# A change to a kernel

A Trainium2 kernel in raw Bass. Each change is traced through the code before it is run; then its result is given, and at the end why.

## The inputs

From the reference program:

~~~python
kernel_name = 'mk_sandwich_d1_jaxref_r4_d56d23'
~~~

The reference program's inputs, by name, type and shape:

~~~text
L0_attn_x: float32 [4, 1024, 512]
L0_attn_Wq: float32 [512, 512]
L0_attn_Wk: float32 [512, 128]
L0_attn_Wv: float32 [512, 128]
L0_attn_Wo: float32 [512, 512]
L0_ffn_gate_w: float32 [64, 512]
L0_ffn_gate_up_proj: float32 [64, 512, 384]
L0_ffn_down_proj: float32 [64, 192, 512]
L0_ffn_shared_gate_w: float32 [384, 512]
L0_ffn_shared_up_w: float32 [384, 512]
L0_ffn_shared_down_w: float32 [512, 384]
~~~

## The kernel

This version passes the check below. Parts that the changes do not touch are left out, as marked.

~~~python
import numpy as np
import concourse.bass as bass
from concourse import mybir
from contextlib import ExitStack
NB, S, D = 4, 1024, 512
H, KVH, HD = 32, 8, 16
REP = H // KVH
P = 128
TT = S // P
NT = NB * TT
DC = D // P
NROT = H + KVH
NQK = NROT * HD
NQKV = NQK + KVH * HD
E, TOPK, CAP = 64, 6, 128
I, SI = 192, 384
IH = I // 2
SIC = SI // P
ROW = D + E + 1
TOKCOL = D + E
# ... lines 21 to 45 stand in the diff
DIAG = [kt * P >= qh * HALF for qh, kt, _ in PUNITS]
# ... lines 47 to 79 stand in the diff
EARLY_BANK = {}
# ... lines 81 to 87 stand in the diff
        def sb(name, shape, dt, where=ctx):
# ... lines 89 to 99 stand in the diff
        gw_sb = sb("gw_sb", [P, DC, E], f32, att)
        shgu_sb = sb("shgu_sb", [P, DC, 2 * SI], f32, att)
# ... lines 102 to 120 stand in the diff
        xin = [sb(f"xin{k}", [P, D], f32, att) for k in range(2)]
        xn = [sb(f"xn{k}", [P, D], f32, att) for k in range(2)]
        st6 = sb("st6", [P, 2, 6], f32, att)
        mv = sb("mv", [P, 2, 2], f32, att)
# ... lines 125 to 138 stand in the diff
        wa.close()
        qa.close()
        wa = ExitStack()
        xres = [sb(f"xres{k}", [P, D], f32, wa) for k in range(2)]
        rden = sb("rden", [P, H], f32, wa)
        an = [sb(f"an{k}", [P, H, HD], f32, wa) for k in range(2)]
        anT = sb("anT", [P, DC, P], f32, wa)
        un = sb("un", [P, D], f32, wa)
        x1 = [sb(f"x1{k}", [P, D], f32, wa) for k in range(2)]
        x2 = [sb(f"x2{k}", [P, ROW], f32, wa) for k in range(4)]
        x2T = sb("x2T", [P, DC, P], f32, wa)
        sgm = sb("sgm", [P, SI], f32, wa)
        hid = sb("hid", [P, SI], f32, wa)
        hidT = sb("hidT", [P, SIC, P], f32, wa)
        ysh = [sb(f"ysh{k}", [P, D], f32, wa) for k in range(2)]
        onehot = sb("onehot", [P, TOPK, E], f32, wa)
        ohpos = sb("ohpos", [P, TOPK, E], f32, wa)
        top8 = sb("top8", [P, 8], f32, wa)
        idx8 = sb("idx8", [P, 8], u32, wa)
        idxf = sb("idxf", [P, TOPK], f32, wa)
# ... lines 159 to 171 left out
        last = ExitStack()
# ... lines 173 to 199 left out
        weights_in = sem("weights_in")
        late_weights_in = sem("late_weights_in")
        disp_blank = sem("disp_blank")
        acc_blank = sem("acc_blank")
        x_in = [sem(f"x_in{k}") for k in range(2)]
# ... lines 205 to 212 stand in the diff
        max_rows = [sem(f"max_rows{k}") for k in range(2)]
        st_done, exp_done, masked = sem("st_done"), sem("exp_done"), sem("masked")
# ... lines 215 to 225 left out
        dn_done, ysh_ready = sem("dn_done"), sem("ysh_ready")
# ... lines 227 to 244 left out
        def end_phase(eng, b, phase):
            eng.drain().then_inc(phase_end, 1)
            wait_apart(eng, phase_end, (b * PHASES + phase + 1) * ENGINES)
        def end_late_phase(eng, k):
            eng.drain().then_inc(phase_end, 1)
# ... lines 250 to 256 left out
        def _(sp):
            for k in range(2):
                sp.dma_start(xin[k][:], x_t[k]).then_inc(x_in[k], 16)
            sp.dma_start(ropec_sb[:], rope_c.rearrange("(t p) c -> p t c", p=P)).then_inc(weights_in, 16)
            sp.dma_start(ropes_sb[:], rope_s.rearrange("(t p) c -> p t c", p=P)).then_inc(weights_in, 16)
            sp.dma_start(wqkv_sb[:], w_qkv.rearrange("(c p) n -> p c n", p=P)).then_inc(weights_in, 16)
            def load_x(b, t):
                sp.dma_start(xin[t % 2][:], x_t[bass.ds(TT * b + t, 1)].squeeze(0)).then_inc(x_in[t % 2], 16)
            with sp.Fori(0, NB) as b:
                for t in range(2, TT):
                    sp.wait_ge(xn_ready, TT * b + t - 1)
                    load_x(b, t)
                def rows(g, half):
# ... lines 270 to 277 stand in the diff
                def clear(g):
                    sp.dma_start(acc2_t[bass.ds(TT * b + g, 1)].squeeze(0), blank[:, 0:D]).then_inc(acc_blank, 16)
                    with sp.If(b < 1):
                        sp.dma_start(blank_rows[bass.ds(g, 1)].squeeze(0),
                                     blank[:].unsqueeze(1).broadcast_to((P, E // KVH, ROW))).then_inc(disp_blank, 16)
# ... lines 283 to 294 left out
                for s in range(TT + 3):
                    if s < TT:
                        if s >= 2:
                            sp.wait_ge(x1_ready, TT * b + s - 1)
                        sp.dma_start(xres[s % 2][:], x_t[bass.ds(TT * b + s, 1)].squeeze(0)).then_inc(xres_in[s % 2], 16)
                    t = s - 1
                    if 0 <= t < TT:
                        sp.wait_ge(x1_ready, TT * b + t + 1)
                        sp.dma_start(x1_t[bass.ds(TT * b + t, 1)].squeeze(0), x1[t % 2][:]).then_inc(x1_out[t % 2], 16)
                    t = s - 3
                    if 0 <= t < TT:
                        sp.wait_ge(ysh_ready, TT * b + t + 1)
                        sp.dma_start(acc_t[bass.ds(TT * b + t, 1)].squeeze(0), ysh[t % 2][:]).then_inc(ysh_out[t % 2], 16)
# ... lines 308 to 312 left out
            def load_weights(e, k):
                sp.dma_start(gu_sb[k][:], w_gu[bass.ds(e, 1)].squeeze(0).rearrange("(c p) n -> p c n", p=P)).then_inc(ew_in[k], 16)
                sp.dma_start(dn_sb[k][:], w_dn[bass.ds(e, 1)].squeeze(0).rearrange("(c p) n -> p c n", p=IH)).then_inc(ew_in[k], 16)
            def load_rows(e, k):
                sp.dma_start(gx[k][:], disp_d[bass.ds(CAP * e, CAP)]).then_inc(gx_in[k], 16)
            def load_x1(i):
                sp.dma_start(x1_all[:, bass.ds(XT * i, XT), :],
                             x1_t[bass.ds(XT * i, XT)].rearrange("n p d -> p n d")).then_inc(x1_back, 16)
# ... lines 321 to 347 left out
            for k in range(FB):
                sp.wait_ge(f_out[k], 16 * ((fin - 1 - k) // FB + 1))
# ... lines 350 to 356 stand in the diff
            with pe.Fori(0, NB) as b:
                def x_transpose(t):
# ... lines 359 to 365 left out
                def qkv_chunk(t, c):
# ... lines 367 to 373 left out
                    last = pe.matmul(acc[:, 512:NQKV], xT[t % 2][:, c, :], wqkv_sb[:, c, 512:NQKV],
                                     start=c == 0, stop=c == DC - 1)
                    if c == DC - 1:
                        last.then_inc(qkv_done, 1)
                def stack_transpose(t, j):
# ... lines 379 to 407 stand in the diff
                    elif before_it:
# ... lines 409 to 439 stand in the diff
                    owner = {}
# ... lines 441 to 462 stand in the diff
                        pe.wait_ge(exp_done, 2 * NP * gg + 2 * i + 2)
                        if DIAG[i]:
                            pe.wait_ge(masked, NDIAG * gg + sum(DIAG[:i + 1]))
                        if i == 0:
                            pe.wait_ge(v_ready, gg + 1)
                            pe.wait_ge(pv_copied, 2 * gg + 1)
                        if i == HALF1:
                            pe.wait_ge(pv_copied, 2 * gg + 2)
                        for h in range(REP):
                            last = pe.matmul(ps[32 * h:32 * h + 32, 6, c0:HALF], v_ones[:, kt, :],
                                             pr[i % SLOTS][:, h, 0:HALF - c0], start=kt == 0,
                                             stop=kt == QPH * (qh + 1) - 1)
                        last.then_inc(pv_done, 1)
# ... lines 476 to 490 stand in the diff
                        if i == T1_STEP and not with_next:
                            pe.wait_ge(sc_reduced, NU * (gg + 1))
                            max_transpose(g, 1, BANK_OF["second"])
                        if i >= LAG:
                            outputs(i - LAG)
                    for k in range(LAG - 1):
# ... lines 497 to 505 stand in the diff
                    t = s - 1
                    if 0 <= t < TT:
# ... lines 508 to 642 left out
        def _(act):
            act.wait_ge(const_ready, 1)
            for rows_past in (acc_d, acc2_d):
                act.dma_start(rows_past[T:T + CAP], blank[:, 0:D]).then_inc(acc_blank, 16)
            act.drain().then_inc(pv_copied, 1)
            for k in range(2):
# ... lines 649 to 671 stand in the diff
                        act.wait_ge(rows_sent, b + 1)
                        for k in range(2):
# ... lines 674 to 682 left out
                            act.dma_start(shdn_sb[:], sh_dn.rearrange("(c p) n -> p c n", p=P)).then_inc(late_weights_in, 16)
                    if s >= 2:
# ... lines 685 to 698 stand in the diff
                    act.wait_ge(pv_done, NP * gg + (HALF1 if half == 0 else NP))
                    act.activation(raw[:, bass.ds(g, 1), half * HALF:(half + 1) * HALF].squeeze(1),
                                   ps[:, 6, :], ACT.Copy).then_inc(pv_copied, 1)
                def group(g, with_next):
                    gg = KVH * b + g
                    for i, (qh, kt, c0) in enumerate(PUNITS):
                        for pair in range(2):
                            act.wait_ge(st_done, 2 * NP * gg + 2 * i + pair + 1)
                            if i >= SLOTS and pair == 0:
# ... lines 708 to 714 stand in the diff
                            copy_outputs(g, 0)
                        if i == T0_STEP and with_next:
                            copy_maxT(g + 1, 0, BANK_OF["first"])
                    copy_outputs(g, 1)
                with act.Fori(0, KVH - 1) as g:
# ... lines 720 to 722 left out
                for s in range(TT + 3):
                    t = s - 1
                    if 0 <= t < TT:
# ... lines 726 to 728 left out
                        act.activation(anT[:].rearrange("p c j -> p (c j)"), ps[:, 2, :], ACT.Copy).then_inc(anT_copied, 1)
                    t = s - 2
                    if 0 <= t < TT:
# ... lines 732 to 734 left out
                        act.activation(x2T[:].rearrange("p c j -> p (c j)"), ps[:, 7, :], ACT.Copy).then_inc(x2T_copied, 1)
                    t = s - 3
                    if 0 <= t < TT:
# ... lines 738 to 740 left out
                        act.activation(hidT[:].rearrange("p c j -> p (c j)"), ps[:, 2, 0:SI], ACT.Copy).then_inc(hidT_copied, 1)
# ... lines 742 to 751 left out
                    if 0 <= t < TT:
# ... lines 753 to 756 left out
                        act.activation(ysh[t % 2][:], ps[:, 3, :], ACT.Copy).then_inc(ysh_ready, 1)
                end_phase(act, b, 2)
            end_late_phase(act, 0)
            def copy_rowsT(e, k):
                act.wait_ge(gxt_done, e + 1)
                act.activation(gxT[k % 2][:].rearrange("p c j -> p (c j)"), ps[:, 0, :], ACT.Copy).then_inc(gxT_copied, 1)
# ... lines 763 to 771 left out
            def hiddenT(e, k):
                act.wait_ge(eht_done, e + 1)
                act.activation(ehT[k % 2][:].rearrange("p c j -> p (c j)"), ps[0:IH, 3, 0:2 * P], ACT.Copy).then_inc(ehT_copied, 1)
# ... lines 775 to 784 left out
            end_late_phase(act, 1)
        @block.vector
# ... lines 787 to 795 stand in the diff
                dve.wait_ge(x_in[k], 16 * ((TT // 2) * b + t // 2 + 1))
                dve.bn_stats(st6[:, k, :], xin[k][:])
                dve.drain()
                dve.bn_aggr(mv[:, k, :], st6[:, k, :])
                dve.drain()
                dve.tensor_scalar(vr[:, k:k + 1], mv[:, k, 1:2], EPS, None, ALU.add).then_inc(var_ready, 1)
            def normalise(b, t):
# ... lines 803 to 807 left out
                dve.tensor_scalar(xn[k][:], xin[k][:], mv[:, k, 0:1], rstd[:, k:k + 1],
                                  ALU.subtract, ALU.mult).then_inc(xn_ready, 1)
# ... lines 810 to 815 stand in the diff
                    k = t % 2
                    dve.wait_ge(qkv_done, n + 1)
                    acc = ps[:, 2 * k:2 * k + 2, :].rearrange("p a n -> p (a n)")
                    qk = acc[:, 0:NQK].rearrange("p (h d) -> p h d", d=HD)
                    qk2 = acc[:, 0:NQK].rearrange("p (h d two) -> p h d two", d=HD // 2, two=2)
# ... lines 821 to 823 left out
                    rb2 = rot_b[:].rearrange("p h (d two) -> p h d two", two=2)
                    dve.tensor_tensor(rot_a[:], qk, cos, ALU.mult)
                    dve.tensor_tensor(rb2[:, :, :, 0], qk2[:, :, :, 1], sn, ALU.mult)
                    dve.tensor_tensor(rb2[:, :, :, 1], qk2[:, :, :, 0], sp_, ALU.mult)
                    dve.tensor_copy(v_all[:, t, :, :], acc[:, NQK:NQKV].rearrange("p (h d) -> p h d", d=HD)).then_inc(qkv_read, 1)
# ... lines 829 to 858 stand in the diff
                    gg = KVH * b + g
                    dve.drain()
                    m = rmax[:, 16 * half:16 * half + 16]
                    if half == 1:
                        dve.tensor_tensor(m, m, rmax[:, 32:48], ALU.max)
# ... lines 864 to 872 stand in the diff
                        normalise(b, s + 1)
# ... lines 874 to 877 left out
                    for k in range(NU):
                        if EARLY_STEP[EARLY[k]] == s:
# ... lines 880 to 887 stand in the diff
                    for u in range(NU):
                        reduce_unit(g, u, BANK_OF[u], u)
                        if u == NU0 - 1:
# ... lines 891 to 895 left out
                def layer_stats(src, t, j, inc):
                    dve.bn_stats(cst6[:, j, :], src)
                    dve.drain()
                    dve.bn_aggr(cmv[:, j, :], cst6[:, j, :])
                    dve.drain()
                    dve.tensor_scalar(cvr[:, j:j + 1], cmv[:, j, 1:2], EPS, None, ALU.add).then_inc(inc, 1)
                for s in range(TT + 3):
                    t = s
                    if t < TT:
# ... lines 905 to 908 left out
                        dve.drain()
                        if t >= 2:
                            dve.wait_ge(t1_done, n - 1)
                        dve.tensor_tensor(an[t % 2][:], rows[:, :, 0:HD],
                                          rden[:].unsqueeze(2).broadcast_to((P, H, HD)), ALU.mult).then_inc(an_ready, 1)
                    t = s - 3
                    if 0 <= t < TT:
# ... lines 916 to 919 left out
                        dve.drain()
                        dve.tensor_reduce(posk[:], ohpos[:], AX, ALU.add)
                        dve.drain()
                        dve.tensor_scalar(over[:], posk[:], float(CAP), float(E * CAP), ALU.is_ge, ALU.mult)
                        dve.scalar_tensor_tensor(slotf[:], idxf[:], float(CAP), posk[:], ALU.mult, ALU.add)
                        dve.drain()
                        dve.tensor_tensor(slot_i[:, t % 4, :], slotf[:], over[:], ALU.add).then_inc(slot_ready, 1)
                    t = s - 1
                    if 0 <= t < TT:
# ... lines 929 to 934 left out
                        dve.tensor_scalar(un[:], ps[:, 3, :], cmv[:, 0, 0:1], crs[:, 0:1],
                                          ALU.subtract, ALU.mult).then_inc(un_ready, 1)
                    t = s - 2
                    if 0 <= t < TT:
# ... lines 939 to 942 left out
                        dve.tensor_reduce(nmax[:], ps[:, 6, 0:E], AX, ALU.max, negate=True).then_inc(nmax_ready, 1)
# ... lines 944 to 993 left out
            def gated(e, k):
                dve.wait_ge(esg_ready, e + 1)
                gu = ps[:, 1 + k % 2, :]
                dve.tensor_tensor(eh[k % 2][:], gu[:, I:2 * I], esg[:], ALU.mult).then_inc(eh_ready, 1)
            def scaled_at(i, k, first=False):
# ... lines 999 to 1003 left out
                dve.tensor_scalar(eo[k][:], ps[:, 4 + k % 2, :], gx[k][:, bass.ds(D + e, 1)], None,
                                  ALU.mult).then_inc(eo_ready, 1)
# ... lines 1006 to 1024 left out
            def f_stats(j):
# ... lines 1026 to 1029 left out
                dve.drain()
                for f in range(FT):
                    dve.bn_stats(fst[:, k, f, :], fb[:, f, :])
                dve.drain()
                for f in range(FT):
                    dve.bn_aggr(fmv[:, k, f, :], fst[:, k, f, :])
                dve.drain()
                dve.tensor_scalar(fvr[:, k, :], fmv[:, k, :, 1], EPS, None, ALU.add).then_inc(fvar_ready, 1)
            f_stats(0)
            for j in range(fin):
# ... lines 1040 to 1043 left out
                for f in range(FT):
                    last = dve.tensor_scalar(fy[j % FB][:, f, :], fy[j % FB][:, f, :], fmv[:, k, f, 0:1], frs[:, k, f:f + 1],
                                             ALU.subtract, ALU.mult)
# ... lines 1047 to 1056 stand in the diff
            pool.memset(blank[:], 0.0)
# ... lines 1058 to 1068 stand in the diff
            pool.drain().then_inc(const_ready, 1)
            def power(b, t):
                n = TT * b + t
                k = t % 2
                pool.wait_ge(var_ready, n + 1)
                pool.tensor_tensor(rstd[:, k:k + 1], vr[:, k:k + 1], minus_half[:, 0:1], ALU.pow).then_inc(rstd_ready, 1)
# ... lines 1075 to 1094 stand in the diff
                def copy_v(g):
                    pool.tensor_copy(v_ones[:, :, 0:HD], v_all[:, :, bass.ds(g, 1), :].squeeze(2)).then_inc(v_ready, 1)
                def group(g, with_next):
                    gg = KVH * b + g
                    d = 0
                    for i, (qh, kt, c0) in enumerate(PUNITS):
                        if DIAG[i]:
                            wait_apart(pool, exp_done, 2 * NP * gg + 2 * i + 2)
                            tile = pr[i % SLOTS][:, :, 0:P]
                            pool.affine_select(out=tile, in_=tile, compare_op=ALU.is_ge, fill=0.0, base=0,
                                               pattern=[[0, REP], [1, P]], channel_multiplier=-1).then_inc(masked, 1)
                            d += 1
                    if with_next:
                        wait_apart(pool, pv_done, NP * (gg + 1))
                        copy_v(g + 1)
# ... lines 1110 to 1114 left out
                pool.wait_ge(disp_blank, 16 * KVH)
                for s in range(TT + 3):
                    t = s - 1
                    if 0 <= t < TT:
# ... lines 1119 to 1127 left out
                        pool.tensor_tensor(x1[k][:], un[:], xres[k][:], ALU.add).then_inc(x1_ready, 1)
# ... lines 1129 to 1182 left out
def rope_tables():
    half = HD // 2
# ... lines 1185 to 1216 left out
~~~

## The check

Each version is built for the chip and then run in the instruction-level simulator with its race detector on. The run must end, and the outputs must be finite and agree with the reference within bounds. A version can fail by a data race, a semaphore race, a deadlock, NaN or inf, wrong values, a read of memory that it has not written, or a refusal by the build. The simulator fills memory that was never written with NaN and refuses most reads of bytes that still belong to an earlier tile. The race detector takes semaphore waits and drains, with what follows from them, as order. Queue order serves between TensorE's matmuls and transposes, except in the row-tile case below; on another engine it does not order a compute instruction's write after an earlier compute instruction's read, whatever the distance. It also counts as data races, when nothing orders them, two engines on one PSUM bank and 32-partition quadrant, reads included; two matmuls from different row tiles of one tiling mode into one bank and quadrant; and two Pool instructions in which different Q7 cores both read or both write the same 16 partitions, the cores being counted from each operand's start partition. A wait on an engine's compute instruction covers its earlier compute instructions. Most reads of SBUF or PSUM bytes last written under another tensor's name are refused, padding included.

## Change 1, to the kernel above

~~~diff
--- before.py
+++ after.py
@@ -21,25 +21,32 @@
 T = NB * S
 EPS = 1e-5
 NEG = -3.0e38
-PIECES = 6
-QROWS = PIECES * HD
-BROWS = QROWS + 2
+SROWS = 3 * HD
+BROWS = SROWS + 2
+ROWT = 64
 HALF = 512
 QPH = HALF // P
+ONE = 2.0 ** 15
+LEAST = 2.0 ** -100
+SCALE_BITS = float(256 << 23)
+UNSCALE = HD ** -0.5 / 16.0
 def score_units():
     first, second = [], []
     for half, out in ((0, first), (1, second)):
         for kh in range(half + 1):
             for q in range(QPH * half, QPH * (half + 1)):
                 w = min(HALF, (q + 1) * P - HALF * kh)
-                n = {128: 4, 256: 2, 384: 1, 512: 1}[w]
-                for h in range(0, REP, n):
-                    out.append((half, q, kh, w, tuple(range(h, h + n))))
+                if 2 * w <= HALF:
+                    out += [(half, q, kh, w, (parity, parity + 2)) for parity in range(2)]
+                else:
+                    out += [(half, q, kh, w, (h,)) for h in range(REP)]
     return first, second
 FIRST, SECOND = score_units()
 UNITS = FIRST + SECOND
 NU = len(UNITS)
 NU0 = len(FIRST)
+PAIRS = [(u, u + 1) for u in range(0, NU, 2)]
+NPAIR = len(PAIRS)
 PUNITS = [(qh, kt, max(0, kt * P - qh * HALF)) for qh in range(2) for kt in range(QPH * (qh + 1))]
 NP = len(PUNITS)
 HALF1 = QPH
@@ -47,33 +54,39 @@
 NDIAG = sum(DIAG)
 SLOTS = 4
 LAG = 2
-TAIL = 2
+TAIL = 1
 def spread():
-    cost = [len(u[4]) * (u[3] + (P if u[1] // QPH == u[2] else 0)) for u in UNITS]
-    total, work = sum(cost[:NU - TAIL]), sum(HALF - c + P for _, _, c in PUNITS)
-    out, done, spent, u = [], 0, 0, 0
+    cost = []
+    for u, _ in PAIRS:
+        half, q, kh, w, heads = UNITS[u]
+        cost.append(len(heads) * (w + (P if q // QPH == kh else 0)))
+    total, work = sum(cost[:NPAIR - TAIL]), sum(HALF - c + P for _, _, c in PUNITS)
+    out, done, spent, k = [], 0, 0, 0
     for _, _, c in PUNITS:
         two = []
         for part in range(2):
             done += (HALF - c + P) / 2
             n = 0
-            while u < NU - TAIL and spent + cost[u] / 2 <= total * done / work + 1:
-                spent += cost[u]
-                u += 1
+            while k < NPAIR - TAIL and spent + cost[k] / 2 <= total * done / work + 1:
+                spent += cost[k]
+                k += 1
                 n += 1
             two.append(n)
         out.append(two)
-    out[-1][1] += NU - TAIL - u
+    out[-1][1] += NPAIR - TAIL - k
     return out
 SPREAD = spread()
 T1_STEP = 1
-T0_UNIT = NU0 + 7
-ORDER = list(range(NU))
-ORDER.insert(T0_UNIT, "first")
+T0_PAIR = NU0 // 2 + 4
+ORDER = list(PAIRS)
+ORDER.insert(T0_PAIR, "first")
 ORDER.insert(sum(map(sum, SPREAD[:T1_STEP + 1])), "second")
-T0_STEP = next(i for i in range(NP) if sum(map(sum, SPREAD[:i + 1])) >= T0_UNIT)
+T0_STEP = next(i for i in range(NP) if sum(map(sum, SPREAD[:i + 1])) >= T0_PAIR)
 BANKS = (0, 1, 7)
-BANK_OF = {item: BANKS[k % 3] for k, item in enumerate(ORDER)}
+BANK_OF = {}
+for _item in ORDER:
+    for _u in (_item if isinstance(_item, tuple) else (_item,)):
+        BANK_OF[_u] = BANKS[len(BANK_OF) % 3]
 EARLY = sorted(range(NU), key=lambda u: UNITS[u][1])
 EARLY_STEP = {u: min(UNITS[u][1] + 4, TT + 1) for u in EARLY}
 LATE_Q = 6
@@ -81,7 +94,8 @@
 for _k, _u in enumerate(EARLY):
     EARLY_BANK[_u] = 7 if UNITS[_u][1] < LATE_Q else BANKS[_k % 3]
 def program(nc, x, w_qkv, w_o, gate_w, w_gu, w_dn, sh_gu, sh_dn, rope_c, rope_s, out, x1_d, acc_d, acc2_d, disp_d):
-    f32, bf16, i32, u32 = mybir.dt.float32, mybir.dt.bfloat16, mybir.dt.int32, mybir.dt.uint32
+    f32, bf16, f16 = mybir.dt.float32, mybir.dt.bfloat16, mybir.dt.float16
+    i32, u32 = mybir.dt.int32, mybir.dt.uint32
     ALU, AX, ACT = mybir.AluOpType, mybir.AxisListType.X, mybir.ActivationFunctionType
     ctx = ExitStack()
     with ctx:
@@ -89,11 +103,11 @@
             return where.enter_context(nc.sbuf_tensor(name, shape, dt))
         def sem(name):
             return ctx.enter_context(nc.semaphore(name))
-        id_b = sb("id_b", [P, P], bf16)
         id_f = sb("id_f", [P, P], f32)
         minus_half = sb("minus_half", [P, TT], f32)
+        id_h = sb("id_h", [P, P], f16)
         ps = ctx.enter_context(nc.psum_tensor("ps", [P, 8, 512], f32))
-        psb = [ps[:, k, :].bitcast(bf16) for k in range(8)]
+        psh = [ps[:, k, :].bitcast(f16) for k in range(8)]
         att = ExitStack()
         wqkv_sb = sb("wqkv_sb", [P, DC, NQKV], f32, att)
         wo_sb = sb("wo_sb", [P, DC, D], f32, att)
@@ -102,19 +116,28 @@
         shdn_sb = sb("shdn_sb", [P, SIC, D], f32, att)
         ropec_sb = sb("ropec_sb", [P, TT, HD], f32, att)
         ropes_sb = sb("ropes_sb", [P, TT, HD], f32, att)
-        causal = sb("causal", [P, P], bf16, att)
+        sel = sb("sel", [P, 2, P], bf16, att)
+        above = sb("above", [P, P + ROWT], bf16, att)
+        wmax = sb("wmax", [P, 2], f32, att)
+        wtop = sb("wtop", [2, 1], f32, att)
+        wdiag = sb("wdiag", [2, 2], f32, att)
+        wpow = sb("wpow", [P, 2], f32, att)
+        wscale = sb("wscale", [P, 2], f32, att)
+        unscale = sb("unscale", [P, 1], f32, att)
+        stk_q = [sb(f"stk_q{k}", [P, H, 4, HD], f16, att) for k in range(2)]
+        stk_k = [sb(f"stk_k{k}", [P, KVH, 2, 4, HD], f16, att) for k in range(2)]
         before = sb("before", [P, P], bf16, att)
         ones_b = sb("ones_b", [P, P], bf16, att)
         iota_e = sb("iota_e", [P, E], f32, att)
         blank = sb("blank", [P, ROW], f32, att)
         tok = sb("tok", [P, 1], f32, att)
-        kT = sb("kT", [P, KVH, S], bf16, att)
+        kT = sb("kT", [P, KVH, S], f16, att)
         v_all = sb("v_all", [P, TT, KVH, HD], f32, att)
         v_ones = sb("v_ones", [P, TT, 32], f32, att)
         raw = sb("raw", [P, KVH, S], f32, att)
         rmax = sb("rmax", [P, 48], f32, att)
-        mb = [sb(f"mb{k}", [P, 32], bf16, att) for k in range(2)]
-        mT = [sb(f"mT{k}", [32, P], bf16, att) for k in range(2)]
+        mb = [sb(f"mb{k}", [P, 32], f16, att) for k in range(2)]
+        mT = [sb(f"mT{k}", [32, P], f16, att) for k in range(2)]
         taken = sb("taken", [P, E], bf16, att)
         pick = sb("pick", [P, E], bf16, att)
         slot_i = sb("slot_i", [P, 4, TOPK], i32, att)
@@ -125,14 +148,12 @@
         vr = sb("vr", [P, 2], f32, att)
         rstd = sb("rstd", [P, 2], f32, att)
         qa = ExitStack()
-        qT = sb("qT", [P, 2, H, HALF], bf16, qa)
+        qT = sb("qT", [P, 2, H // 2, HALF], f16, qa)
         wa = ExitStack()
         xT = [sb(f"xT{k}", [P, DC, P], f32, wa) for k in range(2)]
         rot_a = sb("rot_a", [P, NROT, HD], f32, wa)
         rot_b = sb("rot_b", [P, NROT, HD], f32, wa)
         rot = [sb(f"rot{k}", [P, NROT, HD], f32, wa) for k in range(2)]
-        rest = sb("rest", [P, NROT, HD], f32, wa)
-        stk = [sb(f"stk{k}", [P, NROT, QROWS], bf16, wa) for k in range(2)]
         wa.close()
         wa = ExitStack()
         pr = [sb(f"pr{k}", [P, REP, HALF], f32, wa) for k in range(SLOTS)]
@@ -205,8 +226,9 @@
         var_ready, rstd_ready, xn_ready = sem("var_ready"), sem("rstd_ready"), sem("xn_ready")
         xt_done, xt_copied = sem("xt_done"), sem("xt_copied")
         qkv_done, qkv_read = sem("qkv_done"), sem("qkv_read")
-        high_ready, rest_ready, mid_ready = sem("high_ready"), sem("rest_ready"), sem("mid_ready")
-        low_ready, repeats_ready = sem("low_ready"), sem("repeats_ready")
+        wmax_ready, wmaxT_done, wtop_ready = sem("wmax_ready"), sem("wmaxT_done"), sem("wtop_ready")
+        wmax_spread, scale_ready = sem("wmax_spread"), sem("scale_ready")
+        rot_ready, high_ready, low_ready = sem("rot_ready"), sem("high_ready"), sem("low_ready")
         stack_done, stack_copied = sem("stack_done"), sem("stack_copied")
         sc_done, sc_reduced = sem("sc_done"), sem("sc_reduced")
         max_ready, maxT_done, maxT_copied = sem("max_ready"), sem("maxT_done"), sem("maxT_copied")
@@ -270,8 +292,10 @@
                     gg = KVH * b + g
                     sp.wait_ge(maxT_copied, 2 * gg + half + 1)
                     for part in range(2):
-                        sp.dma_start(qT[QROWS + part:QROWS + part + 1, half, bass.ds(REP * g, REP), :],
-                                     mT[half][16 * part:16 * part + 16, :]).then_inc(max_rows[half], 16)
+                        for parity in range(2):
+                            row = ROWT * parity + SROWS + part
+                            sp.dma_start(qT[row:row + 1, half, bass.ds(2 * g, 2), :],
+                                         mT[half][16 * part + 8 * parity:16 * part + 8 * parity + 8, :]).then_inc(max_rows[half], 16)
                 rows(0, 0)
                 end_phase(sp, b, 0)
                 blank_rows = disp_d.rearrange("(g e p) c -> g p e c", g=KVH, p=P)
@@ -350,7 +374,12 @@
         @block.tensor
         def _(pe):
             pe.wait_ge(const_ready, 1)
-            pe.wait_ge(weights_in, 16 * 3)
+            pe.wait_ge(wmax_ready, 1)
+            pe.transpose(ps[0:2, 7, 0:P], wmax[:], id_f[:]).then_inc(wmaxT_done, 1)
+            pe.wait_ge(wtop_ready, 1)
+            pe.matmul(ps[:, 7, 0:2], v_ones[0:2, 0:4, :].rearrange("p t c -> p (t c)"), wdiag[:],
+                      start=True, stop=True).then_inc(wmax_spread, 1)
+            pe.wait_ge(scale_ready, 1)
             XTB = 6
             def bank2(k):
                 return ps[:, 2 * k:2 * k + 2, :].rearrange("p a n -> p (a n)")
@@ -379,29 +408,45 @@
                     n = TT * b + t
                     if j == 0:
                         pe.wait_ge(low_ready, n + 1)
-                        pe.wait_ge(repeats_ready, n + 1)
-                    if 5 * t + j >= 2:
-                        pe.wait_ge(stack_copied, 5 * n + j - 1)
-                    bank = psb[4 + (5 * t + j) % 2]
-                    for h in range(8):
-                        last = pe.transpose(bank[0:QROWS, h * P:(h + 1) * P], stk[t % 2][:, 8 * j + h, :], id_b[:])
+                    if 3 * t + j >= 2:
+                        pe.wait_ge(stack_copied, 3 * n + j - 1)
+                    bank = psh[4 + (3 * t + j) % 2]
+                    for i in range(8):
+                        if j < 2:
+                            src = stk_q[t % 2][:, 16 * j + 2 * i:16 * j + 2 * i + 2, :, :].rearrange("p h k d -> p (h k d)")
+                        else:
+                            src = stk_k[t % 2][:, i, :, :, :].rearrange("p r k d -> p (r k d)")
+                        last = pe.transpose(bank[:, i * P:(i + 1) * P], src, id_h[:])
                     last.then_inc(stack_done, 1)
-                def score_unit(g, u, bank):
-                    half, q, kh, w, heads = UNITS[u]
-                    for k, h in enumerate(heads):
-                        o = ps[:, bank, k * w:(k + 1) * w]
-                        diag = q // QPH == kh
-                        last = pe.matmul(o, qT[0:QROWS, half, bass.ds(REP * g + h, 1), q % QPH * P:(q % QPH + 1) * P].squeeze(1),
-                                         kT[0:QROWS, bass.ds(g, 1), kh * HALF:kh * HALF + w].squeeze(1),
-                                         start=True, stop=not diag)
-                        if diag:
-                            last = pe.matmul(o[:, w - P:w], id_b[:], causal[:], start=False, stop=True)
-                    last.then_inc(sc_done, 1)
+                def score_unit(g, units):
+                    done = []
+                    for k in range(len(UNITS[units[0][0]][4])):
+                        stage = []
+                        for u, bank in units:
+                            half, q, kh, w, heads = UNITS[u]
+                            h = heads[k]
+                            r = ROWT * (h % 2)
+                            o = ps[:, bank, k * w:(k + 1) * w]
+                            diag = q // QPH == kh
+                            last = pe.matmul(o, qT[r:r + SROWS, half, 2 * g + h // 2, q % QPH * P:(q % QPH + 1) * P],
+                                             kT[r:r + SROWS, g, kh * HALF:kh * HALF + w], start=True, stop=not diag)
+                            if diag:
+                                stage.append((o, r, w))
+                            elif k == len(heads) - 1:
+                                last.then_inc(sc_done, 1)
+                        for o, r, w in stage:
+                            pe.matmul(o[:, w - P:w], sel[r:r + ROWT, 0, :], above[r:r + ROWT, r:r + P],
+                                      start=False, stop=False)
+                        for o, r, w in stage:
+                            last = pe.matmul(o[:, w - ROWT:w], sel[r:r + ROWT, 1, :], above[r:r + ROWT, r:r + ROWT],
+                                             start=False, stop=True)
+                            if k == len(heads) - 1:
+                                last.then_inc(sc_done, 1)
                 def early_unit(k):
                     u = EARLY[k]
                     q, bank = UNITS[u][1], EARLY_BANK[u]
                     if k == 0 or UNITS[EARLY[k - 1]][1] != q:
-                        pe.wait_ge(stack_copied, 5 * (TT * b + q + 1))
+                        pe.wait_ge(stack_copied, 3 * (TT * b + q + 1))
                     before_it = [j for j in range(k) if EARLY_BANK[EARLY[j]] == bank]
                     if bank == 7 and EARLY_STEP[u] > TT and EARLY_STEP[EARLY[before_it[-1]]] <= TT:
                         pe.wait_ge(maxT_copied, 2 * KVH * b + 1)
@@ -409,31 +454,29 @@
                         pe.wait_ge(sc_reduced, NU * KVH * b + before_it[-1] + 1)
                     elif bank < 2:
                         pe.wait_ge(qkv_read, TT * b + TT - 1)
-                    score_unit(0, u, bank)
+                    score_unit(0, [(u, bank)])
                 x_transpose(0)
                 for s in range(TT + 2):
                     if s == TT + 1:
                         pe.wait_ge(max_ready, 2 * KVH * b + 1)
                         pe.wait_ge(sc_reduced, NU * KVH * b + sum(EARLY_STEP[u] <= TT for u in EARLY))
-                        pe.transpose(psb[7][0:32, 0:P], mb[0][:], id_b[:]).then_inc(maxT_done, 1)
+                        pe.transpose(psh[7][0:32, 0:P], mb[0][:], id_h[:]).then_inc(maxT_done, 1)
                     early = [k for k in range(NU) if EARLY_STEP[EARLY[k]] == s]
                     for c in range(DC):
                         if s < TT:
                             qkv_chunk(s, c)
-                        if s >= 2:
+                        if s >= 2 and c < 3:
                             stack_transpose(s - 2, c)
                         if early and c >= 1:
                             early_unit(early.pop(0))
                     if s + 1 < TT:
                         x_transpose(s + 1)
-                    if s >= 2:
-                        stack_transpose(s - 2, 4)
                     for k in early:
                         early_unit(k)
                 end_phase(pe, b, 0)
                 def max_transpose(g, half, bank):
                     pe.wait_ge(max_ready, 2 * (KVH * b + g) + half + 1)
-                    pe.transpose(psb[bank][0:32, 0:P], mb[half][:], id_b[:]).then_inc(maxT_done, 1)
+                    pe.transpose(psh[bank][0:32, 0:P], mb[half][:], id_h[:]).then_inc(maxT_done, 1)
                 def group(g, with_next):
                     gg = KVH * b + g
                     order = list(ORDER) if with_next else []
@@ -441,22 +484,23 @@
                     def scores_of_next(n):
                         while order and (n > 0 or order[0] in ("first", "second")):
                             item = order.pop(0)
-                            bank = BANK_OF[item]
-                            if bank not in owner:
-                                pe.wait_ge(sc_reduced, NU * (gg + 1))
-                            elif owner[bank] == "second":
-                                pe.wait_ge(maxT_copied, 2 * gg + 2)
-                            elif owner[bank] == "first":
-                                pe.wait_ge(maxT_copied, 2 * gg + 3)
+                            for u in item if isinstance(item, tuple) else (item,):
+                                bank = BANK_OF[u]
+                                if bank not in owner:
+                                    pe.wait_ge(sc_reduced, NU * (gg + 1))
+                                elif owner[bank] == "second":
+                                    pe.wait_ge(maxT_copied, 2 * gg + 2)
+                                elif owner[bank] == "first":
+                                    pe.wait_ge(maxT_copied, 2 * gg + 3)
+                                else:
+                                    pe.wait_ge(sc_reduced, NU * (gg + 1) + owner[bank] + 1)
+                                owner[bank] = u
+                            if item == "first":
+                                max_transpose(g + 1, 0, BANK_OF[item])
+                            elif item == "second":
+                                max_transpose(g, 1, BANK_OF[item])
                             else:
-                                pe.wait_ge(sc_reduced, NU * (gg + 1) + owner[bank] + 1)
-                            owner[bank] = item
-                            if item == "first":
-                                max_transpose(g + 1, 0, bank)
-                            elif item == "second":
-                                max_transpose(g, 1, bank)
-                            else:
-                                score_unit(g + 1, item, bank)
+                                score_unit(g + 1, [(u, BANK_OF[u]) for u in item])
                                 n -= 1
                     def outputs(i):
                         qh, kt, c0 = PUNITS[i]
@@ -476,15 +520,16 @@
                     for i, (qh, kt, c0) in enumerate(PUNITS):
                         for pair in range(2):
                             if i == 0 and pair == 0:
-                                pe.wait_ge(max_rows[0], 32 * (gg + 1))
+                                pe.wait_ge(max_rows[0], 64 * (gg + 1))
                             if i == HALF1 and pair == 0:
-                                pe.wait_ge(max_rows[1], 32 * (gg + 1))
+                                pe.wait_ge(max_rows[1], 64 * (gg + 1))
                             if i >= 1:
                                 pe.wait_ge(exp_done, 2 * NP * gg + 2 * i + pair - 1)
                             for h in range(2):
+                                r = ROWT * h
                                 last = pe.matmul(ps[:, 2 + 2 * pair + h, 0:HALF - c0],
-                                                 kT[0:BROWS, bass.ds(g, 1), kt * P:(kt + 1) * P].squeeze(1),
-                                                 qT[0:BROWS, qh, bass.ds(REP * g + 2 * pair + h, 1), c0:HALF].squeeze(1),
+                                                 kT[r:r + BROWS, g, kt * P:(kt + 1) * P],
+                                                 qT[r:r + BROWS, qh, 2 * g + pair, c0:HALF],
                                                  start=True, stop=True)
                             last.then_inc(st_done, 1)
                             scores_of_next(SPREAD[i][pair])
@@ -497,9 +542,8 @@
                         outputs(NP - LAG + k)
                     scores_of_next(TAIL)
                     outputs(NP - 1)
-                with pe.Fori(0, KVH - 1) as g:
-                    group(g, True)
-                group(KVH - 1, False)
+                for g in range(KVH):
+                    group(g, g < KVH - 1)
                 end_phase(pe, b, 1)
                 pe.wait_ge(late_weights_in, 16 * 4)
                 for s in range(TT + 3):
@@ -649,23 +693,34 @@
                 act.sem_inc(x1_out[k], 16)
                 act.sem_inc(ysh_out[k], 16)
             act.sem_inc(rows_sent, 1)
+            act.wait_ge(scale_ready, 1)
+            factor = act.alloc_register("factor")
+            act.reg_load(factor, unscale[0:1, 0:1].bitcast(i32))
             with act.Fori(0, NB) as b:
                 def copy_xT(t):
                     act.wait_ge(xt_done, TT * b + t + 1)
                     act.activation(xT[t % 2][:].rearrange("p c j -> p (c j)"), ps[:, 6, :], ACT.Copy).then_inc(xt_copied, 1)
                 def copy_stack(t, j):
                     n = TT * b + t
-                    act.wait_ge(stack_done, 5 * n + j + 1)
-                    src = psb[4 + (5 * t + j) % 2][0:QROWS, :].rearrange("p (h j) -> p h j", j=P)
-                    dst = (qT[0:QROWS, t // QPH, 8 * j:8 * j + 8, t % QPH * P:(t % QPH + 1) * P] if j < 4 else kT[0:QROWS, :, t * P:(t + 1) * P])
+                    act.wait_ge(stack_done, 3 * n + j + 1)
+                    src = psh[4 + (3 * t + j) % 2].rearrange("p (h j) -> p h j", j=P)
+                    dst = (qT[:, t // QPH, 8 * j:8 * j + 8, t % QPH * P:(t % QPH + 1) * P] if j < 2 else kT[:, :, t * P:(t + 1) * P])
                     act.activation(dst, src, ACT.Copy).then_inc(stack_copied, 1)
-                def middle(t):
-                    act.wait_ge(rest_ready, TT * b + t + 1)
-                    act.activation(stk[t % 2][:, :, 4 * HD:5 * HD], rest[:], ACT.Copy).then_inc(mid_ready, 1)
+                def highs(t):
+                    n = TT * b + t
+                    k = t % 2
+                    act.wait_ge(rot_ready, n + 1)
+                    if t >= 2:
+                        act.wait_ge(stack_done, 3 * (n - 1))
+                    act.activation(stk_q[k][:, :, 0:3:2, :],
+                                   rot[k][:, 0:H, :].unsqueeze(2).broadcast_to((P, H, 2, HD)), ACT.Copy)
+                    act.activation(stk_k[k][:].rearrange("p g r k d -> p (g r) (k d)")[:, :, 0:2 * HD],
+                                   rot[k][:, H:NROT, :].unsqueeze(2).broadcast_to((P, KVH, 4, HD)),
+                                   ACT.Copy).then_inc(high_ready, 1)
                 def copy_maxT(g, half, bank):
                     gg = KVH * b + g
                     act.wait_ge(maxT_done, 2 * gg + half + 1)
-                    act.activation(mT[half][:], psb[bank][0:32, 0:P], ACT.Copy).then_inc(maxT_copied, 1)
+                    act.activation(mT[half][:], psh[bank][0:32, 0:P], ACT.Copy).then_inc(maxT_copied, 1)
                 copy_xT(0)
                 for s in range(TT + 2):
                     if s == 2:
@@ -685,14 +740,11 @@
                         copy_stack(s - 2, 0)
                         copy_stack(s - 2, 1)
                     if 1 <= s <= TT:
-                        middle(s - 1)
+                        highs(s - 1)
                     if s >= 2:
                         copy_stack(s - 2, 2)
-                        copy_stack(s - 2, 3)
                     if s + 1 < TT:
                         copy_xT(s + 1)
-                    if s >= 2:
-                        copy_stack(s - 2, 4)
                 end_phase(act, b, 0)
                 def copy_outputs(g, half):
                     gg = KVH * b + g
@@ -708,7 +760,7 @@
                                 act.wait_ge(pv_done, NP * gg + i - SLOTS + 1)
                             act.activation(pr[i % SLOTS][:, 2 * pair:2 * pair + 2, 0:HALF - c0],
                                            ps[:, 2 + 2 * pair:4 + 2 * pair, 0:HALF - c0], ACT.Exp,
-                                           scale=HD ** -0.5).then_inc(exp_done, 1)
+                                           scale=factor).then_inc(exp_done, 1)
                         if i == T1_STEP:
                             copy_maxT(g, 1, BANK_OF["second"])
                         if i == HALF1 + LAG - 1:
@@ -787,9 +839,9 @@
         def _(dve):
             dve.wait_ge(const_ready, 1)
             dve.memset(taken[:], 0.0)
-            dve.memset(kT[QROWS:P, :, :], 1.0)
-            dve.drain()
-            dve.wait_ge(weights_in, 16 * 3)
+            for k in range(2):
+                dve.memset(stk_k[k][:, :, :, 3, :], ONE)
+                dve.memset(stk_q[k][:, :, 3, :], 0.0)
             def stats(b, t):
                 n = TT * b + t
                 k = t % 2
@@ -810,6 +862,26 @@
             for t in range(2):
                 stats(0, t)
                 normalise(0, t)
+            qk_w = ((0, wqkv_sb[:, :, 0:H * HD]), (1, wqkv_sb[:, :, H * HD:NQK]))
+            dve.wait_ge(weights_in, 16 * 3)
+            for j, w in qk_w:
+                last = dve.tensor_reduce(wmax[:, j:j + 1], w, mybir.AxisListType.XY, ALU.max, apply_absolute_value=True)
+            last.then_inc(wmax_ready, 1)
+            dve.wait_ge(wmaxT_done, 1)
+            dve.tensor_reduce(wtop[:], ps[0:2, 7, 0:P], AX, ALU.max)
+            dve.drain()
+            dve.tensor_scalar(wdiag[:], id_f[0:2, 0:2], wtop[:], None, ALU.mult).then_inc(wtop_ready, 1)
+            dve.wait_ge(wmax_spread, 1)
+            dve.tensor_scalar(wpow[:], ps[:, 7, 0:2], LEAST, None, ALU.max)
+            dve.drain()
+            dve.tensor_scalar(wpow[:].bitcast(i32), wpow[:].bitcast(i32), 0x7F800000, None, ALU.bitwise_and)
+            dve.drain()
+            dve.tensor_scalar(wscale[:].bitcast(i32), wpow[:].bitcast(i32), -1.0, SCALE_BITS, ALU.mult, ALU.add)
+            dve.scalar_tensor_tensor(unscale[:], wpow[:, 0:1], UNSCALE, wpow[:, 1:2], ALU.mult, ALU.mult)
+            dve.drain()
+            for j, w in qk_w:
+                dve.tensor_scalar(w, w, wscale[:, j:j + 1], None, ALU.mult)
+            dve.drain().then_inc(scale_ready, 1)
             with dve.Fori(0, NB) as b:
                 def rotate(t):
                     n = TT * b + t
@@ -829,30 +901,15 @@
                     dve.drain()
                     if t >= 2:
                         dve.wait_ge(low_ready, n - 1)
-                        dve.wait_ge(stack_done, 5 * (n - 1))
-                    dve.tensor_tensor(rot[k][:], rot_a[:], rot_b[:], ALU.add)
-                    dve.drain()
-                    dve.tensor_copy(stk[k][:, :, 0:HD], rot[k][:]).then_inc(high_ready, 1)
-                    dve.drain()
-                    first = stk[k][:, 0:H, 0:HD]
-                    dve.tensor_copy(stk[k][:, 0:H, HD:2 * HD], first)
-                    dve.tensor_copy(stk[k][:, 0:H, 2 * HD:3 * HD], first)
-                    firstk = stk[k][:, H:NROT, 0:HD]
-                    dve.tensor_copy(stk[k][:, H:NROT, 3 * HD:4 * HD], firstk)
-                    dve.tensor_copy(stk[k][:, H:NROT, 5 * HD:6 * HD], firstk)
-                def repeat_middle(t):
-                    n = TT * b + t
-                    k = t % 2
-                    dve.wait_ge(mid_ready, n + 1)
-                    dve.tensor_copy(stk[k][:, 0:H, 3 * HD:4 * HD], stk[k][:, 0:H, 4 * HD:5 * HD])
-                    dve.tensor_copy(stk[k][:, H:NROT, HD:2 * HD], stk[k][:, H:NROT, 4 * HD:5 * HD]).then_inc(repeats_ready, 1)
+                        dve.wait_ge(stack_done, 3 * (n - 1))
+                    dve.tensor_tensor(rot[k][:], rot_a[:], rot_b[:], ALU.add).then_inc(rot_ready, 1)
                 def reduce_unit(g, u, bank, k):
                     half, q, kh, w, heads = UNITS[u]
                     dve.wait_ge(sc_done, NU * (KVH * b + g) + k + 1)
                     n = len(heads)
                     base = 16 * (half + kh)
-                    dst = rmax[:, base:base + 16].rearrange("p (h q) -> p h q", q=QPH)
-                    dve.tensor_reduce(dst[:, heads[0]:heads[0] + n, q % QPH],
+                    dst = rmax[:, base:base + 16].rearrange("p (r h q) -> p r h q", r=2, q=QPH)
+                    dve.tensor_reduce(dst[:, heads[0] % 2, heads[0] // 2:heads[0] // 2 + n, q % QPH],
                                       ps[:, bank, 0:n * w].rearrange("p (h k) -> p h k", k=w),
                                       AX, ALU.max).then_inc(sc_reduced, 1)
                 def finish_half(g, half):
@@ -864,9 +921,9 @@
                         dve.drain()
                     if not isinstance(g, int):
                         dve.wait_ge(maxT_done, 2 * gg + half - 1)
-                    dve.tensor_scalar(mb[half][:, 0:16], m, -1.0, None, ALU.mult)
+                    dve.tensor_scalar(mb[half][:, 0:16], m, -1.0 / ONE, None, ALU.mult)
                     dve.drain()
-                    dve.scalar_tensor_tensor(mb[half][:, 16:32], m, -1.0, mb[half][:, 0:16],
+                    dve.scalar_tensor_tensor(mb[half][:, 16:32], m, -1.0 / ONE, mb[half][:, 0:16],
                                              ALU.mult, ALU.subtract).then_inc(max_ready, 1)
                 for s in range(TT + 2):
                     if 1 <= s and s + 1 < TT:
@@ -880,8 +937,6 @@
                             reduce_unit(0, EARLY[k], EARLY_BANK[EARLY[k]], k)
                             if k == NU0 - 1:
                                 finish_half(0, 0)
-                    if 1 <= s <= TT:
-                        repeat_middle(s - 1)
                 finish_half(0, 1)
                 end_phase(dve, b, 0)
                 def maxima(g):
@@ -1047,10 +1102,11 @@
                 last.then_inc(fn_ready, 1)
         @block.gpsimd
         def _(pool):
-            for m in (id_b, id_f):
+            for m in (id_h, id_f):
                 pool.memset(m[:], 0.0)
             pool.memset(minus_half[:], -0.5)
-            pool.memset(causal[:], 0.0)
+            pool.memset(sel[:], 0.0)
+            pool.memset(above[:], 0.0)
             pool.memset(before[:], 0.0)
             pool.memset(ones_b[:], 1.0)
             pool.memset(v_ones[:], 1.0)
@@ -1058,11 +1114,17 @@
             pool.iota(tok[:], pattern=[[0, 1]], base=0, channel_multiplier=1, allow_small_or_imprecise_dtypes=True)
             pool.iota(iota_e[:], pattern=[[1, E]], base=0, channel_multiplier=0, allow_small_or_imprecise_dtypes=True)
             pool.drain()
-            for m in (id_b, id_f):
+            for m in (id_h, id_f):
                 pool.affine_select(out=m[:], in_=m[:], compare_op=ALU.not_equal, fill=1.0, base=0,
                                    pattern=[[-1, P]], channel_multiplier=1)
-            pool.affine_select(out=causal[:], in_=causal[:], compare_op=ALU.is_ge, fill=NEG, base=0,
-                               pattern=[[-1, P]], channel_multiplier=1)
+            for k in range(2):
+                part = sel[:, k, ROWT * k:ROWT * k + ROWT]
+                for base in (0, -ROWT):
+                    pool.affine_select(out=part, in_=part, compare_op=ALU.not_equal, fill=1.0, base=base,
+                                       pattern=[[-1, ROWT]], channel_multiplier=1)
+                    pool.drain()
+            pool.affine_select(out=above[:], in_=above[:], compare_op=ALU.is_ge, fill=NEG, base=0,
+                               pattern=[[-1, P + ROWT]], channel_multiplier=1)
             pool.affine_select(out=before[:], in_=before[:], compare_op=ALU.is_ge, fill=1.0, base=0,
                                pattern=[[-1, P]], channel_multiplier=1)
             pool.iota(blank[:, TOKCOL:TOKCOL + 1].bitcast(i32), pattern=[[0, 1]], base=T, channel_multiplier=1)
@@ -1075,20 +1137,16 @@
             power(0, 0)
             power(0, 1)
             with pool.Fori(0, NB) as b:
-                def pieces(t):
+                def lows(t):
                     n = TT * b + t
                     k = t % 2
                     pool.wait_ge(high_ready, n + 1)
-                    if t >= 1:
-                        pool.wait_ge(low_ready, n)
-                    pool.tensor_tensor(rest[:], rot[k][:], stk[k][:, :, 0:HD], ALU.subtract).then_inc(rest_ready, 1)
-                    pool.wait_ge(mid_ready, n + 1)
-                    pool.tensor_tensor(stk[k][:, 0:H, 5 * HD:6 * HD], rest[:, 0:H, :], stk[k][:, 0:H, 4 * HD:5 * HD], ALU.subtract)
-                    pool.tensor_tensor(stk[k][:, H:NROT, 2 * HD:3 * HD], rest[:, H:NROT, :],
-                                       stk[k][:, H:NROT, 4 * HD:5 * HD], ALU.subtract).then_inc(low_ready, 1)
+                    pool.tensor_tensor(stk_q[k][:, :, 1, :], rot[k][:, 0:H, :], stk_q[k][:, :, 0, :], ALU.subtract)
+                    pool.tensor_tensor(stk_k[k][:, :, :, 2, :], rot[k][:, H:NROT, :].unsqueeze(2).broadcast_to((P, KVH, 2, HD)),
+                                       stk_k[k][:, :, :, 0, :], ALU.subtract).then_inc(low_ready, 1)
                 for s in range(TT + 1):
                     if s >= 1:
-                        pieces(s - 1)
+                        lows(s - 1)
                     if s + 2 < TT:
                         power(b, s + 2)
                 end_phase(pool, b, 0)
~~~

### Trace

1. Hunks in order.
- Constants: `SROWS`=48, `BROWS`=50, `ROWT`=64. Score units hold heads of one parity and are paired; `TAIL`=1.
- `BANK_OF` is now indexed per unit.
- Tensors: f16 `kT`, `qT`, `mb`, `mT`, `stk_q`, `stk_k`; bf16 `sel`, `above`; small weight-scale tensors. `rest`, `stk`, `causal`, `id_b` go.
- SP: `rows` issues four DMAs.
- PE: weight-maximum prologue, 3 stack transposes per tile, paired scores, row tiles, Python loop over `g`.
- ACT: register scale, `highs`.
- DVE: weight scaling, `rotate`, `reduce_unit`, `finish_half`.
- Pool: constants, `lows`.

2. Units. Half 0 gives 2+2+4+4=12, so `NU0`=12; half 1 gives 16+12=28; `NU`=40, `NPAIR`=20. Every (q, kh) block has an even count, so a pair shares q, kh, w and diagonal and has parities 0 and 1.

3. Does the prologue order its bytes? DVE reduces `wqkv_sb` after `weights_in` 48 and increments `wmax_ready`; PE transposes into bank 7; DVE reads after `wmaxT_done`; PE writes bank 7 again only after `wtop_ready`, and leaves it after `scale_ready`. `v_ones[0:2,...]` is all ones from Pool's memset, before `const_ready`. DVE has drains between each write and read of `wtop` and `wpow`, and the in-place weight scaling follows several drains after the reduction. The removed PE wait on `weights_in` is carried by `scale_ready`. DVE's `normalise(0,t)` needs only Pool and SP, so no cycle.

4. Are the scale values right? An exponent field e gives scale bits (256-e)<<23, hence 2^(2-k) for a maximum of exponent k; scaled weights stay under 8. The integers are multiples of 2^23 no larger than 2^31, so the fp32 ALU is exact. `unscale` = wq·wk·HD^-0.5/16 undoes both factors. Rotated q and k lie far under the f16 limit, and maxima divided by 2^15 fit too. An error in the max rows cancels in the softmax, since one shift serves both numerator and denominator.

5. Stack layout. q pieces are high, low, high, 0; k pieces are high, high, low, ONE. The products are qh·kh, ql·kh, qh·kl. A transpose of two heads puts the odd head at partitions 64-127; `2*g+h//2` and `r=ROWT*(h%2)` match. The `stk_k` destination in `highs` is [16,32] against a source [8,4,16]: 512 elements in the same order. Every `kT` and `qT` partition is now written by `copy_stack`, so removing the `kT` memset leaves no unwritten row. Piece 3 is memset once by DVE, and those tensors live in `att`, so no reuse overwrites it between batches.

6. Stack reuse, t=2, n=2. DVE waits `low_ready` 1 and `stack_done` 3, then writes `rot`; ACT waits `rot_ready` 3 and `stack_done` 3, covering tile 0's three transposes; Pool waits `high_ready`. PE waits `low_ready`, which follows the high copies. Tile 0 of a later batch is behind the phase end. PSUM banks 4 and 5: transfer index 3n+j waits count 3n+j-1, the same bank's previous copy. The sequence `copy_stack` 0, 1, `highs`, `copy_stack` 2 needs only earlier PE work and, in `highs`, DVE's `rot_ready` for that tile.

7. Max rows. The column is 8·parity+4·(h//2)+q; the source is `16*part+8*parity`, eight rows of 128 to a [1,2,512] destination. Four DMAs make 64, matching `64 * (gg + 1)`. Zeros from `copy_stack` into rows 48-49 precede on ACT the `maxT_copied` that SP awaits. Score matmuls read only 48 rows of each tile, so they miss these bytes.

8. Could row tiles share a bank and quadrant? The Trainium skill's PSUM page says two row tiles of one mode must not write one bank at once. In a pair, consecutive `BANK_OF` entries differ modulo 3; inside a unit all heads have one parity; the `sel` matmuls use the same `r`. Handover passes through `sc_reduced` or `maxT_copied` waits. Early units in bank 7 wait on the previous one's reduction. The st matmuls put h in bank `2+2*pair+h`, always the same tile there.

9. Accumulation. Per the PSUM page, a starting matmul clears bits over its bank and quadrants. Head k's mask matmuls finish in issue order before head k+1 starts in that bank; the partner is in another bank. Mask: rows 0-63 get NEG where j>q over 128 columns, rows 64-127 over the last 64 columns; this is the full triangle, and -3e38 fits bf16. `sc_done` increments come in unit order.

10. Deadlock over banks? Costs total 10624 without the tail, work 6144, ratio 1.729. Cumulative pairs by step: 2, 3, 5, 5, 7, 9, 12. "second" is at index 3, popped at step 1 part 0. Its bank is next needed by the first unit of pair 4 at step 2 part 1, after ACT's copy at step 1. "first" follows pair 9, popped at step 6 part 0; its sequence index 21 shares a bank with index 24, the first unit of pair 11, in step 6 part 1. There PE waits for `copy_maxT` at `T0_STEP`=6, after exp pair 1, whose st matmuls are already issued; that exp needs `pv_done` for output 2, issued at step 4, and `copy_outputs` at 5 needs output 3, issued at step 5. It advances.

11. Early phase. Units by q number 2,2,4,4,6,6,8,8. Up to step 8 that is 18, matching the wait before the max transpose. Unit 18, in bank 7, waits `maxT_copied`; ACT's copy for it stands in left-out lines. Units with q≥6 in banks 0 and 1 wait `qkv_read` of 7 tiles, covering t=6.

12. `rmax` reuse: each `finish_half` starts with a drain, which separates the earlier read of `m` from the next group's writes to it. `mb` is guarded by its unchanged `maxT_done` wait.

13. Pool constants have drains between the two in-place selects on `sel`, and a drain before `const_ready`. `lows` operands have at most three free dimensions. Space: `qT` falls 32 KiB against about 13 KiB added to `att`. ACT loads `factor` after `scale_ready`; the Trainium skill does not say how a register scale is decoded, so this remains a small doubt.

14. No printed line yields a fault. The riskiest access is the pair of row tiles writing at once; consecutive `BANKS[len(BANK_OF) % 3]` entries close it. Remaining risk is builder acceptance of the register scale and the reshaped activation operands. The forecast is a pass.

Verdict before the run: it passes the check (chance of passing: 75 in 100).

### Result

The version failed with a data race.

~~~text
RaceCondition: Single-core race (core 0)
WRITE(xT0) without proper synchronization with prior op READ(ysh0) that updates ysh_out0 to 80, but this WRITE only waited on ysh_out0 >= 64. The prior op is SDMA packets on HWDGE queue of SP (qSPDynamicHW) engines 0,1,2,3,4,5,6,7,8,9,10,11,12,13,14,15 (#115 on engine 0).
Prior Instruction I-329 :  SP DMACopy wait:S[ysh_ready]>=R[SP_tmp_107] out=[dt.float32@acc_scratch_set:R[SP_tmp_103][[512, 128], [1, 512]], R64[SP_bcreg1_lo:SP_bcreg1_hi]] in=[dt.float32@ysh0_set:[[512, 128], [1, 512]], R64[SP_bcreg1_lo:SP_bcreg1_hi]] queue=qSPDynamicHW mode=Copy oob_is_err=True cce_op=AluOpType.bypass single_packet=False ant_dge_precooked=True  update:S[ysh_out0]+=16
Current Instruction I-5344 : ACT Activation wait:S[xt_done]>=R[Activation_tmp_5341] out=[dt.float32@xT0_set:[[512, 128], [1, 512]]] in=[dt.float32@ps_set+3072:[[4096, 128], [1, 512]], 0, 1, 0] func=ActivationFunctionType.Copy  update:S[xt_copied]++1
~~~

## Trying a fix

ACT's `copy_xT` overwrites `ysh0` bytes still being read by SP's store. The preset 16 plus batch 0's four stores (t=0, 2, 4, 6) makes 80; ACT's count of 64 likely comes from its left-out reuse wait at t=6. The change halves `qT` to 32768 bytes per partition. Tensors from `xres` to `hidT` take at least 32400, so `ysh0` now crosses into `xT0`, and `ysh1` into `xT0` and `xT1`. The phase end orders engines, not DMA completion; any store wait at `s == 2` comes too late. ACT needs all stores first: `16 * ((TT // 2) * b + 1)`, for both buffers, before `copy_xT(0)`. That also orders DVE's `rot_a` writes, through PE. `x1` and `x2` stay under `qT`.

~~~diff
--- before.py
+++ after.py
@@ -722,4 +722,6 @@
                     act.wait_ge(maxT_done, 2 * gg + half + 1)
                     act.activation(mT[half][:], psh[bank][0:32, 0:P], ACT.Copy).then_inc(maxT_copied, 1)
+                for k in range(2):
+                    act.wait_ge(ysh_out[k], 16 * ((TT // 2) * b + 1))
                 copy_xT(0)
                 for s in range(TT + 2):
~~~

Both `ysh` buffers are then fully stored before the next batch touches `xT`. The counts are 16, 80, 144 and 208; batch 0 passes on the preset, and later batches wait for stores that SP has issued without needing new ACT work, so no cycle arises. No address or space total moves. The run had already passed batch 0, but the late phase and its overlays in left-out lines are untested after the layout shift. That leaves the main doubt. Chance of passing: 79 in 100.

The patched version passed the check.

The pass bears out the missing completion waits, and also clears the late phase that the forecast doubted; the patched version was not run on a chip. The patch cures the fault for both `ysh` buffers and keeps the whole change. It gives up the overlap of a batch's last stores with the next batch's first `xT` copy. Waiting on SP before its last phase end of a batch would likely serve too, though those lines are left out.

## Why change 1 failed

The deciding rule rests on the Trainium skill's DMA page: only a DMA's full completion count, and no lesser one, tells that all its data has moved. ACT had waited for 64 where the last store from `ysh0` brings the count to 80. SP's `end_phase` drain waits for no DMA.

In the kernel before the change, counted from the start of `qT` and without padding, `xT0` began at byte 65,536, past `ysh1`'s end at 36,496, so `copy_xT(0)` touched no bytes of a store in flight. A chip could store overwritten rows to `acc_t`, since nothing orders the two.

The trace in hindsight. Step 13 stopped short: the figures in "`qT` falls 32 KiB against about 13 KiB added to `att`" hold, but it treated the shrink as free space only, and not as a move of every tensor allocated behind `qT`.

`sb` allocates on nested stacks, and the printed `wa.close()`, `qa.close()` and the list from `xres` to `ysh` give the new overlap by addition. `copy_xT(0)` stands before the `s == 2` waits, and SP's `dma_start` from `ysh` is asynchronous, so the risk showed in the printed lines. Only a wait in left-out lines could have closed it, and the message shows that none did.

Step 6's "behind the phase end" holds for the engine accesses it speaks of; no step asked whether a DMA was still reading bytes that `xT0` takes over. Step 14's "No printed line yields a fault" is therefore false, since `copy_xT(0)` is printed; the step named the wrong riskiest access, and its list of remaining risks missed the one that struck. The counts rechecked, 40 units, 10624 cost and 18 early units, are right. The doubt over `scale=factor` in steps 13 and 14 is answered by the patched version, which keeps that line and passed.

To carry over. When a change resizes a buffer whose bytes are reused by later tensors on an allocation stack, recompute the byte ranges of both phases and check, for every DMA that reads or writes among them, that the new accesses which conflict with it are ordered after its completion, as by a wait for its full count on the same engine or on one that the access follows.
